# A change to a kernel

A Trainium2 kernel in raw Bass. Each change is traced through the code before it is run; then its result is given, and at the end why.

## The inputs

From the reference program:

~~~python
kernel_name = 'mk_gnn_resnorm_d4_gnn_r8_68a773'
~~~

The reference program's inputs, by name, type and shape:

~~~text
x: float32 [6250, 128]
src: int32 [106250]
dst: int32 [106250]
edge_type_8: int32 [106250]
edge_weight: float32 [106250]
L0_gnn_coef1: float32 [8, 4]
L0_gnn_bases1: float32 [4, 128, 128]
L0_gnn_loopw1: float32 [128, 128]
L0_gnn_bias1: float32 [128]
L0_gnn_coef2: float32 [8, 4]
L0_gnn_bases2: float32 [4, 128, 128]
L0_gnn_loopw2: float32 [128, 128]
L0_gnn_bias2: float32 [128]
L0_gnn_coef3: float32 [8, 4]
L0_gnn_bases3: float32 [4, 128, 128]
L0_gnn_loopw3: float32 [128, 128]
L0_gnn_bias3: float32 [128]
L1_gnn_W: float32 [128, 256]
L1_gnn_b: float32 [128]
L2_gnn_w1: float32 [8, 128, 128]
L2_gnn_sl1: float32 [128, 128]
L2_gnn_b1: float32 [128]
L2_gnn_w2: float32 [8, 128, 128]
L2_gnn_sl2: float32 [128, 128]
L2_gnn_b2: float32 [128]
L3_gnn_W: float32 [128, 256]
L3_gnn_b: float32 [128]
~~~

## The kernel

This version passes the check below. Parts that the changes do not touch are left out, as marked.

~~~python
import concourse.bass as bass
from concourse import mybir
from contextlib import ExitStack
F32 = mybir.dt.float32
BF16 = mybir.dt.bfloat16
I32 = mybir.dt.int32
ALU = mybir.AluOpType
ACT = mybir.ActivationFunctionType
AX = mybir.AxisListType
DVE = mybir.EngineType.DVE
SP = mybir.EngineType.SP
D = 128
N_NODES = 6250
N_EDGES = 106250
N_RELS = 8
N_BASES = 4
WIN = 16
KEYS = WIN * N_RELS
HALF = 8
RING = 2 * HALF
BLOCKS = 8
BLOCK = 104
TILES = BLOCKS * BLOCK
TURNS = TILES // RING
CHUNK = 512
SUB = CHUNK // D
CHUNKS = -(-N_NODES // CHUNK)
NP = CHUNKS * CHUNK
LAST = N_NODES - (CHUNKS - 1) * CHUNK
LAG = 4
PARTS = 3
MAX_PASSES = -(-N_NODES // WIN)
FAR = 100000.0
EPS = 1e-5
BUCKET = 64
BUCKETS = NP // BUCKET
PADS = N_EDGES // D
ROW = D + 2
GROUP = 4
GROUPS = TILES // GROUP
DEEP = 8
ROUNDS = GROUPS // DEEP
SPAN = 2 * BUCKET
TRASH = TILES * D
MAX_SWEEPS = BUCKETS
BLOCK_EDGES = HALF * D
BLOCKS_OF = NP // D
PAD_BUCKET = -(-N_NODES // BUCKET)
NATURAL = KEYS + WIN
THRESHOLDS = NATURAL + D
REL, MEAN = "relational", "mean"
LAYERS = [
    dict(kind=REL, src="x", lin=0, add=("x",), norm=False),
    dict(kind=REL, src="h", lin=1, add=("h",), norm=False),
    dict(kind=REL, src="h", lin=2, add=("h", "x"), norm=True),
    dict(kind=MEAN, mean=0, weighted=True, norm=True),
    dict(kind=REL, src="x", lin=3, add=(), norm=False),
    dict(kind=REL, src="h", lin=4, add=("x",), norm=True),
    dict(kind=MEAN, mean=1, weighted=False, norm=True),
]
REL_BEFORE = [sum(x["kind"] == REL for x in LAYERS[:n]) for n in range(len(LAYERS) + 1)]
MEAN_BEFORE = [sum(x["kind"] == MEAN for x in LAYERS[:n]) for n in range(len(LAYERS) + 1)]
NORM_BEFORE = [sum(x["norm"] for x in LAYERS[:n]) for n in range(len(LAYERS) + 1)]
NORMS = sum(x["norm"] for x in LAYERS)
KEPT_BEFORE = [sum(not x["norm"] for x in LAYERS[:n]) for n in range(len(LAYERS) + 1)]
def chunk_loop(eng, step):
    with eng.Fori(0, CHUNKS // 4) as i:
        for j in range(4):
            step(i * 4 + j, j, i)
    for c in range(CHUNKS // 4 * 4, CHUNKS):
        step(c, c % 4, c // 4)
def edge_passes(eng, P, more, before, turn, opened=None, moved=None):
    with eng.If(more > 0):
        with eng.Fori(0, more) as p:
            if opened:
                opened(p)
            with eng.Fori(0, TURNS) as i:
                turn(i, eng.snap(P * (before * TURNS) + p * TURNS + i))
            if moved:
                moved(p)
def edge_chunks(nc, eng, P, more, before, turn, round_end, step, last):
    def rounds(c):
        start = eng.value_load(round_end[0:1, bass.ds(c, 1)], min_val=0, max_val=TURNS)
        end = eng.value_load(round_end[0:1, bass.ds(c + 1, 1)], min_val=0, max_val=TURNS)
        with eng.If(start < end):
            with eng.Fori(0, end - start) as n:
                i = nc.s_assert_within(start + n, min_val=0, max_val=TURNS - 1,
                                       skip_runtime_bounds_check_because="rounds before end, which is TURNS at most")
                turn(i, eng.snap(P * (before * TURNS) + more * TURNS + i))
        return end
# ... lines 91 to 98 left out
def sum_sweeps(eng, left, turn, moved=None):
    with eng.If(left > 0):
        with eng.Fori(0, left) as p:
            with eng.Fori(0, ROUNDS) as i:
                turn(i, eng.snap(p * ROUNDS + i))
            if moved:
                moved(p)
# ... lines 106 to 118 left out
def is_chunk(c):
    return type(c) is not int or 0 <= c < CHUNKS
def cols(c):
    return bass.ds(c * CHUNK, CHUNK)
def build(nc, x, x_cols, src, src_cols, dst, etype, weight_cols, coefs, bases, loops, rel_ws, mean_ws, biases, mean_biases, out):
    with ExitStack() as ctx:
        def sb(name, shape, dt=F32):
            return ctx.enter_context(nc.sbuf_tensor(name, shape, dt))
        def bank(name):
            return ctx.enter_context(nc.psum_tensor(name, [128, 512], F32))
        def sem(name):
            return ctx.enter_context(nc.semaphore(name))
        tables = [nc.dram_tensor(f"h_table{n}", (NP, D), F32, kind="Internal").ap() for n in range(2)]
        sorted_rows = nc.dram_tensor("sorted_rows", (2 * TILES * D + 4 * D, ROW), F32, kind="Internal").ap()
        bucket_flat = nc.dram_tensor("bucket_flat", (TILES * D,), I32, kind="Internal").ap()
        off_flat = nc.dram_tensor("off_flat", (TILES * D,), I32, kind="Internal").ap()
# ... lines 135 to 137 left out
        nodes = {"x": xT, "h": hT}
        edges_i = sb("edges_i", [D, 3, BLOCKS * D], I32)
        dst_i, type_i = (edges_i[0:BLOCK, n, :].rearrange("p (c e) -> p c e", e=D) for n in range(2))
        srcT_i = edges_i[:, 2, 0:TILES + RING]
# ... lines 142 to 148 left out
        posT = sb("posT", [D, TILES])
        pos_i = sb("pos_i", [D, TILES], I32)
        first_window = sb("first_window", [1, TILES], I32)
        window = sb("window", [1, TILES], I32)
        passes = sb("passes", [1, 2], I32)
        round_end = sb("round_end", [1, CHUNKS + 1], I32)
        tile_i = sb("tile_i", [BLOCK, BLOCKS], I32)
        tile_round = sb("tile_round", [BLOCK, BLOCKS])
        chunk_end = sb("chunk_end", [BLOCK, CHUNKS])
        begun = sb("begun", [BLOCK, CHUNKS, BLOCKS])
        begun_last = sb("begun_last", [BLOCK, CHUNKS])
        chunk_round = sb("chunk_round", [CHUNKS, 1])
        span_row = sb("span_row", [1, 2])
        span_i = sb("span_i", [1, 2], I32)
        ident = sb("ident", [128, 128])
        ones = sb("ones", [128, 128])
        iota = sb("iota", [128, THRESHOLDS + BUCKETS])
        eps = sb("eps", [128, 1])
        lane = sb("lane", [128, 1])
        unused_i = sb("unused_i", [128, 4], I32)
        near_lane = sb("near_lane", [128, 1])
        edge_of = sb("edge_of", [128, GROUPS])
        zero = sb("zero", [128, 2 * BLOCKS_OF])
        basis = sb("basis", [D, 3, N_BASES, D])
# ... lines 173 to 184 left out
        ring = sb("ring", [D, DEEP * GROUP * ROW])
        rows_in = ring[:, 0:RING * D].rearrange("p (s d) -> p s d", d=D)
# ... lines 187 to 197 left out
        bucket_of = edges_i[0:BUCKETS, 0:2, 0:BLOCK_EDGES // 2]
        bucket_hot = ring[0:BUCKETS, RING * D:RING * D + BLOCK_EDGES]
        ranked = ring[0:BUCKETS, RING * D + BLOCK_EDGES:RING * D + 2 * BLOCK_EDGES]
        run = sb("run", [D, BLOCK_EDGES])
        before = run[:, 0:HALF * BUCKETS].rearrange("p (s b) -> p s b", b=BUCKETS)
# ... lines 203 to 235 left out
        SUM = [bank("sum0"), bank("sum1")]
        MSG = [bank("msg0"), bank("msg1")]
        LIN = [bank("lin0"), bank("lin1")]
        IOTA = bank("iota_ps")
        AGG = bank("agg")
        COUNTED = LIN[0]
        consts_set = sem("consts_set")
        src_in, dst_in, type_in, wgt_in = sem("src_in"), sem("dst_in"), sem("type_in"), sem("wgt_in")
        weights_in, late_weights_in = sem("weights_in"), sem("late_weights_in")
        dve_step = sem("dve_step")
        src_cast, key_set, low_set = sem("src_cast"), sem("key_set"), sem("low_set")
        turned_in = sem("turned_in")
        tables_set = sem("tables_set")
        row_read = sem("row_read")
        passes_set = sem("passes_set")
        gathered = [sem(f"gathered{s}") for s in range(RING)]
        onehot_ready = [sem(f"onehot_ready{q}") for q in range(4)]
        summed = [sem(f"summed{q}") for q in range(4)]
        evacuated = [sem(f"evacuated{q}") for q in range(4)]
        messaged = [sem(f"messaged{h}") for h in range(2)]
        added = sem("added")
        pass_moved = sem("pass_moved")
        waits_passed = sem("waits_passed")
        window_set = sem("window_set")
        win_in = [sem(f"win_in{q}") for q in range(4)]
        src_flat_in, flats_set, flats_out = sem("src_flat_in"), sem("flats_set"), sem("flats_out")
        bucket_in = [sem(f"bucket_in{h}") for h in range(2)]
        bucket_used = [sem(f"bucket_used{h}") for h in range(2)]
        rank_step, ranked_set, pos_summed, pos_kept = sem("rank_step"), sem("ranked_set"), sem("pos_summed"), sem("pos_kept")
        totals_set, totals_in = sem("totals_set"), sem("totals_in")
# ... lines 266 to 301 left out
        rows_dma = [sem(f"rows_dma{j}") for j in range(2)]
        back_turned, x_kept = sem("back_turned"), sem("x_kept")
        block = ctx.enter_context(nc.Block())
        X_LOADS = ((0, 3), (3, 6), (6, 9), (9, CHUNKS))
        def dma_before(l, j):
            return l * len(range(j, CHUNKS, 2))
        OPENED = 16
        GATHER_PASS = 16 * TURNS
        def count(P, p, layers_before, i):
            return P * (layers_before * TURNS) + p * TURNS + i
        def apart(eng):
            eng.sem_inc(waits_passed, 1)
        def store(eng, l, c, j):
            eng.wait_ge(rows_ready, c + (l * CHUNKS + 5))
            if l < len(LAYERS) - 1:
                eng.dma_start(tables[l % 2][cols(c), :].rearrange("(k p) d -> p k d", p=D),
                              rows[:, j, :, :]).then_inc(rows_dma[j], 16)
            elif type(c) is int and c == CHUNKS - 1:
                eng.dma_start(out[c * CHUNK:N_NODES, :], rows[0:LAST, j, 0, :]).then_inc(rows_dma[j], 16)
            else:
                eng.dma_start(out[cols(c), :].rearrange("(k p) d -> p k d", p=D),
                              rows[:, j, :, :]).then_inc(rows_dma[j], 16)
        @block.sync
        def _(sp):
            block_of = "(c p e) -> p c e"
            sp.dma_start(dst_i, dst.rearrange(block_of, p=BLOCK, e=D)).then_inc(dst_in, 16)
            sp.dma_start(srcT_i, src_cols).then_inc(src_in, 16)
            sp.dma_start(type_i, etype.rearrange(block_of, p=BLOCK, e=D)).then_inc(type_in, 16)
            for n, (c, c_end) in enumerate(X_LOADS):
                sp.dma_start(xT[:, c * CHUNK:c_end * CHUNK], x_cols[:, c * CHUNK:c_end * CHUNK]).then_inc(x_in[n], 16)
            sp.wait_ge(key_set, 1)
            sp.dma_start(bucket_i, src[0:TILES * D].rearrange(block_of, p=BLOCK, e=D)).then_inc(src_flat_in, 16)
            sp.wait_ge(flats_set, 2)
            sp.dma_start(off_flat.rearrange(block_of, p=BLOCK, e=D), off_i).then_inc(flats_out, 16)
            sp.dma_start(bucket_flat.rearrange(block_of, p=BLOCK, e=D), bucket_i).then_inc(flats_out, 16)
            sp.wait_ge(flats_out, 32)
            def load_flat(row, to, landed, h, first):
                sp.dma_start(to[:, h, :], row[bass.ds(first * D, to.shape[2])].partition_broadcast(to.shape[0]))\
                  .then_inc(landed[h], 16)
            with sp.Fori(0, 2 * TURNS) as n:
                for h in range(2):
                    sp.wait_ge(bucket_used[h], n + 1)
                    load_flat(bucket_flat, bucket_of, bucket_in, h, n * HALF + HALF // 2 * h)
            for h in range(2):
                sp.wait_ge(bucket_used[h], 2 * TURNS + 1)
            P = sp.value_load(passes[0:1, 0:1], min_val=1, max_val=MAX_PASSES)
            l = [x["kind"] for x in LAYERS].index(MEAN)
            for j in range(2):
                sp.wait_ge(rows_dma[j], 16 * dma_before(l, j) + 16)
            with sp.Fori(0, P) as p:
                sp.wait_ge(window_set, p + 1)
                apart(sp)
                with sp.Fori(0, TURNS) as i:
                    k = sp.snap(count(P, p, 0, i))
                    for h in range(2):
                        sp.wait_ge(near_ready[h], k + 1)
                        load_flat(off_flat, near_off, off_in, h, i * RING + HALF * h)
                        _, starts = nc.values_load_multi_w_load_instructions(
                            window[0:1, bass.ds(i * RING + HALF * h, HALF)], engines=[SP], min_val=0,
                            max_val=NP - WIN,
                            skip_runtime_bounds_check_because="starts are destinations, held to NP - WIN on the chip")
                        for s in range(HALF):
                            q = 2 * h + s // 4
                            if s % 4 == 0:
                                sp.wait_ge(expanded[q], k + 1)
                            sp.dma_start(win_rows[:, HALF * h + s, :],
                                         tables[(l - 1) % 2][bass.ds(starts[s], WIN), :]).then_inc(win_in[q], 16)
            sp.wait_ge(all_scattered, P + 1)
            apart(sp)
            sp.wait_ge(groups_set, 1)
            sweeps = sp.value_load(sweeps_i[0:1, 0:1], min_val=1, max_val=MAX_SWEEPS)
            with sp.Fori(0, sweeps) as p:
                n = sp.snap(p * GROUPS)
                for i in range(ROUNDS):
                    for g in range(DEEP):
                        G = DEEP * i + g
                        sp.wait_ge(grouped, n + (G + 1))
                        sp.dma_start(group_in[:, g, :, :].rearrange("p k c -> p (k c)"),
                                     sorted_rows[G * GROUP * D:(G + 1) * GROUP * D, :].rearrange("(p k) c -> p (k c)", k=GROUP))\
                          .then_inc(group_landed[g], 16)
            for j in range(2):
                sp.wait_ge(rows_dma[j], 16 * dma_before(len(LAYERS), j) + 16)
        @block.gpsimd
        def _(pool):
            nc.gpsimd.memset(ident[:, :], 0.0).then_inc(consts_set, 1)
            nc.gpsimd.memset(ones[:, :], 1.0).then_inc(consts_set, 1)
            nc.gpsimd.memset(eps[:, :], EPS).then_inc(consts_set, 1)
            nc.gpsimd.iota(iota[:, 0:KEYS].rearrange("p (r v) -> p r v", v=WIN), [[1, N_RELS], [N_RELS, WIN]],
                           base=0, channel_multiplier=0, allow_small_or_imprecise_dtypes=True).then_inc(consts_set, 1)
            nc.gpsimd.iota(iota[:, KEYS:KEYS + WIN], [[1, WIN]], base=0, channel_multiplier=0,
# ... lines 392 to 410 left out
            pool.wait_ge(src_in, 16)
            pool.wait_ge(passes_set, 1)
            P = pool.value_load(passes[0:1, 0:1], min_val=1, max_val=MAX_PASSES)
            more = pool.value_load(passes[0:1, 1:2], min_val=0, max_val=MAX_PASSES - 1)
            for l, layer in enumerate(LAYERS):
                r, m = REL_BEFORE[l], MEAN_BEFORE[l]
                if layer["kind"] == MEAN:
                    if m == 0:
# ... lines 419 to 421 left out
                        for q in range(4):
                            nc.gpsimd.indirect_dma_start(
                                out=sorted_rows, out_offset=bass.IndirectOffsetOnAxis(ap=unused_i[:, q:q + 1], axis=0),
                                in_=iota[:, 0:ROW], in_offset=None).then_inc(scattered[q], 16)
                        with pool.Fori(0, P) as p:
                            pool.wait_ge(place_set, p + 1)
                            apart(pool)
                            k = pool.snap(count(P, p, 0, 0))
                            for i in range(TURNS):
                                for q in range(4):
# ... lines 432 to 434 left out
                                    for s in range(4 * q, 4 * q + 4):
                                        t = RING * i + s
                                        nc.gpsimd.indirect_dma_start(
                                            out=sorted_rows, out_offset=bass.IndirectOffsetOnAxis(ap=pos_i[:, t:t + 1], axis=0),
                                            in_=scat[:, s, :], in_offset=None).then_inc(scattered[q], 16)
                            for q in range(4):
                                pool.wait_ge(scattered[q], p * (64 * TURNS) + (64 * TURNS + OPENED))
# ... lines 442 to 444 left out
                        with pool.Fori(0, sweeps) as p:
                            n = pool.snap(p * ROUNDS)
                            for i in range(ROUNDS):
                                for g in range(DEEP):
                                    G = DEEP * i + g
# ... lines 450 to 457 left out
                    for j in range(2):
                        pool.wait_ge(rows_dma[j], 16 * dma_before(l, j) + 16)
                    with pool.Fori(0, sweeps) as p:
                        n = pool.snap(sweeps * GROUPS + p * GROUPS)
                        for i in range(ROUNDS):
                            for g in range(DEEP):
                                G = DEEP * i + g
# ... lines 465 to 472 left out
                    continue
                rows_of = x if l == 0 else tables[(l - 1) % 2]
                if l:
                    for j in range(2):
                        pool.wait_ge(rows_dma[j], 16 * dma_before(l, j) + 16)
                with pool.Fori(0, P) as p:
                    pool.sem_inc(pass_opened, 1)
                    k = pool.snap(count(P, p, r, 0))
                    for i in range(TURNS):
                        for h in range(2):
                            pool.wait_ge(summed[2 * h + 1], k + (i + 1))
                            apart(pool)
                            for s in range(HALF * h, HALF * (h + 1)):
                                nc.gpsimd.indirect_dma_start(
                                    out=rows_in[:, s, :], out_offset=None, in_=rows_of[:, :],
                                    in_offset=bass.IndirectOffsetOnAxis(ap=srcT_i[:, i * RING + s:i * RING + s + 1], axis=0),
                                ).then_inc(gathered[s], 16)
                    with pool.If(p < more):
                        pool.wait_ge(summed[3], count(P, p, r, TURNS) + 1)
                        apart(pool)
                        for h in range(2):
                            pool.inc_swdge_sem(gathered[HALF * h:HALF * (h + 1)], [GATHER_PASS] * HALF, mode="sub")
        @block.scalar
        def _(act):
            act.sem_inc(evacuated[2], 1)
# ... lines 498 to 510 left out
            act.wait_ge(src_in, 16)
            act.activation(srcT[:, :], srcT_i, ACT.Copy).then_inc(src_cast, 1)
            for n, (tile, banks) in enumerate(((keyT, SUM), (offT, MSG))):
                for b in range(2):
# ... lines 515 to 525 left out
            def keep_x(stage, c, bank):
                act.wait_ge(back_turned, c + (stage * CHUNKS + 5))
                act.activation(xT[:, cols(c)], bank[:, :], ACT.Copy).then_inc(x_kept, 1)
            def start_acc(layer, c, j):
                act.wait_ge(acc_lin, c + (REL_BEFORE[LAYERS.index(layer)] * CHUNKS + 1))
                act.activation(acc[:, cols(c)], LIN[j % 2][:, :], ACT.Identity,
                               bias=bias[:, layer["lin"]:layer["lin"] + 1]).then_inc(acc_set, 1)
            act.wait_ge(passes_set, 1)
            act.wait_ge(round_ends_set, 1)
            P = act.value_load(passes[0:1, 0:1], min_val=1, max_val=MAX_PASSES)
            more = act.value_load(passes[0:1, 1:2], min_val=0, max_val=MAX_PASSES - 1)
            for l, layer in enumerate(LAYERS):
                rel = layer["kind"] == REL
                r = REL_BEFORE[l]
                if rel:
                    chunk_loop(act, lambda c, j, n: start_acc(layer, c, j))
                    def keep_pos(i):
                        act.wait_ge(pos_summed, i + (r * TURNS + 2))
                        act.activation(posT[:, bass.ds(i * HALF + r * (TURNS * HALF), HALF)], AGG[:, 0:HALF], ACT.Copy)\
                           .then_inc(pos_kept, 1)
                    def evacuate_ranking(i, k):
                        evacuate(i, k)
                        keep_pos(i)
                    def evacuate(i, k):
                        for h in range(2):
                            act.wait_ge(messaged[h], k + 1)
                            for q in (2 * h, 2 * h + 1):
                                act.wait_ge(summed[q], k + 1 + q % 2)
                                act.activation(
                                    sums[:, h, :, 4 * (q % 2):4 * (q % 2) + 4, :].rearrange("p r t v -> p t r v"),
                                    SUM[q % 2][:, :].rearrange("p (t r v) -> p t r v", t=4, v=WIN),
                                    ACT.Copy).then_inc(evacuated[q], 1)
                else:
                    m = MEAN_BEFORE[l]
                    def keep_own(c, n):
                        act.wait_ge(own_turned, n + (c + 1))
                        act.activation(hT[:, cols(c)], SUM[c % 2][:, :], ACT.Copy).then_inc(own_kept, 1)
                    def tags(k, i):
                        for q in range(4):
                            four = bass.ds(i * RING + 4 * q, 4)
                            act.wait_ge(scattered[q], k * 64 + OPENED)
                            act.activation(scat[:, 4 * q:4 * q + 4, D], srcT[:, four], ACT.Copy)
                            act.activation(scat[:, 4 * q:4 * q + 4, D + 1], dstT[:, four], ACT.Copy).then_inc(tagged[q], 1)
                    if m == 0:
                        act.wait_ge(lows_in, 2)
                        with act.Fori(0, P) as p:
                            for c in range(CHUNKS):
                                keep_own(c, p * CHUNKS)
                                with act.Fori(0, TURNS // CHUNKS) as u:
                                    i = u + TURNS // CHUNKS * c
                                    tags(act.snap(count(P, p, 0, i)), i)
                    else:
                        for c in range(CHUNKS):
                            keep_own(c, P * CHUNKS)
                def buffer_free(c, j, n):
                    act.wait_ge(rows_dma[j], n * 16 + (16 * dma_before(l, j) + 16))
                if not layer["norm"]:
                    def rows_out(c, j, n, end):
                        if is_chunk(c - 1):
                            act.wait_ge(turned, c + (l * CHUNKS + 2))
                            buffer_free(c - 1, 1 - j, n if j else n - 1)
                            act.activation(rows[:, 1 - j, :, :].rearrange("p k d -> p (k d)"), LIN[1 - j][:, :],
                                           ACT.Copy).then_inc(rows_ready, 1)
                        if is_chunk(c - 2):
                            store(act, l, c - 2, j)
# ... lines 591 to 595 left out
                def deviate(c, j):
                    act.wait_ge(var_ready, c + (n_norm * CHUNKS + 1))
                    act.activation(std[:, j, :], mv[:, j, :, 1], ACT.Sqrt, bias=eps[:, 0:1]).then_inc(std_ready, 1)
                def norm_step(c, j, n, end):
                    if is_chunk(c - 2):
                        deviate(c - 2, j)
                    if is_chunk(c - 3):
                        store(act, l, c - 3, 1 - j)
                        if not last_layer:
                            keep_x(n_norm, c - 3, AGG)
# ... lines 606 to 612 left out
        def _(pe):
# ... lines 614 to 626 left out
            def turn_table(tile, banks):
                for b in range(2):
                    for c in range(4):
                        last = nc.tensor.transpose(banks[b][:, c * BLOCK:(c + 1) * BLOCK], tile[:, 4 * b + c, :],
                                                   ident[0:BLOCK, 0:BLOCK])
                    last.then_inc(turned_in, 1)
# ... lines 633 to 640 left out
            turn_table(type_f, SUM)
            pe.wait_ge(passes_set, 1)
            turn_table(dst_f, MSG)
            pe.wait_ge(weights_in, 16 * 4)
            nc.tensor.matmul(AGG[:, 0:3 * N_RELS * N_BASES], ones[0:1, :], coef_row[:, :],
                             start=True, stop=True).then_inc(turned_in, 1)
            def back(layer, c, j):
                n = NORM_BEFORE[LAYERS.index(layer)]
                pe.wait_ge(rows_ready, c + (LAYERS.index(layer) * CHUNKS + 5))
                pe.wait_ge(x_kept, c + (n * CHUNKS + 2))
                for s in range(SUB):
                    last = nc.tensor.transpose(AGG[:, s * D:(s + 1) * D], rows[:, j, s, :], ident[:, :])
                last.then_inc(back_turned, 1)
            def own(layer, c, j):
                r = REL_BEFORE[LAYERS.index(layer)]
                pe.wait_ge(acc_set, c + (r * CHUNKS + 1))
                nc.tensor.matmul(LIN[j % 2][:, :], loop_w[:, layer["lin"], :],
                                 nodes[layer["src"]][:, cols(c)], start=True, stop=True).then_inc(acc_lin, 1)
            pe.wait_ge(round_ends_found, 1)
            pe.wait_ge(tables_set, 5)
# ... lines 661 to 666 left out
            P = pe.value_load(passes[0:1, 0:1], min_val=1, max_val=MAX_PASSES)
            more = pe.value_load(passes[0:1, 1:2], min_val=0, max_val=MAX_PASSES - 1)
            for l, layer in enumerate(LAYERS):
                rel = layer["kind"] == REL
                r = REL_BEFORE[l]
                if rel:
# ... lines 673 to 690 left out
                    if layer["lin"] < 3:
                        W = mix_w
                        pe.wait_ge(part, layer["lin"] + 1)
                    else:
                        W = rel_w[:, layer["lin"] - 3, :, :]
# ... lines 696 to 702 left out
                    def opened(p):
                        pe.wait_ge(pass_opened, P * r + p + 1)
                        apart(pe)
                    def sum_pos(i):
                        pe.wait_ge(ranked_set, i + (r * TURNS + 1))
                        pe.wait_ge(pos_kept, i + (r * TURNS + 1))
                        for t in range(HALF):
                            last = nc.tensor.matmul(AGG[:, t:t + 1], ranked[:, t * D:(t + 1) * D], ones[0:BUCKETS, 0:1],
                                                    start=True, stop=True)
                        last.then_inc(pos_summed, 1)
                    def messages_ranking(i, k):
                        messages(i, k)
                        sum_pos(i)
                    def messages(i, k):
                        for h in range(2):
                            for q in (2 * h, 2 * h + 1):
                                pe.wait_ge(onehot_ready[q], k + 1)
                                pe.wait_ge(evacuated[(q + 2) % 4], k + 1)
                                for t in range(4):
                                    pe.wait_ge(gathered[4 * q + t], i * 16 + (GATHER_PASS * r + 16))
                                    last = nc.tensor.matmul(SUM[q % 2][:, t * KEYS:(t + 1) * KEYS], rows_in[:, 4 * q + t, :],
                                                            onehot[:, 4 * q + t, :], start=True, stop=True)
                                last.then_inc(summed[q], 1)
                            for q in (2 * h, 2 * h + 1):
                                pe.wait_ge(evacuated[q], k + 1 + h)
                            pe.wait_ge(added, k * RING + HALF * h + HALF)
                            for n in range(N_RELS):
                                last = nc.tensor.matmul(MSG[h][:, 0:HALF * WIN], W[:, n, :],
                                                        sums[:, h, n, :, :].rearrange("p t v -> p (t v)"),
                                                        start=(n == 0), stop=(n == N_RELS - 1))
                            last.then_inc(messaged[h], 1)
                else:
                    pe.wait_ge(x_kept, 2 + CHUNKS * NORM_BEFORE[l])
                    m = MEAN_BEFORE[l]
                    def own_rows(c, n):
                        pe.wait_ge(own_kept, n + (c + 1))
                        apart(pe)
                        rows_of = SUM[c % 2]
                        nc.tensor.matmul(rows_of[:, :].rearrange("p (s d) -> p s d", d=D), ones_bf[:, :],
                                         bias_parts[:, m * D:(m + 1) * D].unsqueeze(1).broadcast_to([PARTS, SUB, D]),
                                         start=True, stop=False)
                        for s in range(SUB):
                            at = c * CHUNK + s * D
                            last = nc.tensor.matmul(rows_of[:, s * D:(s + 1) * D], xT[:, at:at + D], mean_wT[:, m, 0, :],
                                                    start=False, stop=(s == SUB - 1))
                        last.then_inc(own_turned, 1)
# ... lines 749 to 806 left out
                def mix_sums(c, j):
                    pe.wait_ge(agg_ready, m * CHUNKS + c + 1)
                    pe.wait_ge(rows_ready, c + (l * CHUNKS + 3))
                    for s in range(SUB):
                        at = c * CHUNK + s * D
                        last = nc.tensor.matmul(LIN[j][:, s * D:(s + 1) * D], acc[:, at:at + D], mean_wT[:, m, 1, :],
                                                start=True, stop=True)
                    last.then_inc(turned, 1)
                def turn(c, j):
                    pe.wait_ge(y_ready, c + (r * CHUNKS + 1))
                    pe.wait_ge(rows_ready, c + (l * CHUNKS + 3))
                    for s in range(SUB):
                        last = nc.tensor.transpose(LIN[j][:, s * D:(s + 1) * D], y[:, j, s * D:(s + 1) * D], ident[:, :])
                    last.then_inc(turned, 1)
                def rel_step(c, j, n, end):
                    if is_chunk(c - 1):
                        turn(c - 1, 1 - j)
                    if layer["norm"] and is_chunk(c - 3):
                        back(layer, c - 3, 1 - j)
                def mean_step(c, j, end):
                    if is_chunk(c - 1):
                        mix_sums(c - 1, 1 - j)
                    if l < len(LAYERS) - 1 and is_chunk(c - 3):
                        back(layer, c - 3, 1 - j)
# ... lines 831 to 839 left out
        def _(dve):
            steps_done = [0]
            def link(ins):
                steps_done[0] += 1
                ins.then_inc(dve_step, 1)
                dve.wait_ge(dve_step, steps_done[0])
# ... lines 846 to 876 left out
            nc.vector.tensor_scalar(passes[:, :], span_i[:, :], WIN.bit_length() - 1, None,
                                    ALU.logical_shift_right).then_inc(passes_set, 1)
            dve.wait_ge(type_in, 16)
            link(nc.vector.tensor_copy(type_f[:, :, :], type_i[:, :, :]))
# ... lines 881 to 895 left out
            dve.wait_ge(round_ends_set, 1)
            dve.wait_ge(passes_set, 1)
            dve.wait_ge(row_read, 1)
            dve.wait_ge(src_cast, 1)
            dve.wait_ge(lanes_set, 5)
            P = dve.value_load(passes[0:1, 0:1], min_val=1, max_val=MAX_PASSES)
            more = dve.value_load(passes[0:1, 1:2], min_val=0, max_val=MAX_PASSES - 1)
            for l, layer in enumerate(LAYERS):
# ... lines 904 to 971 left out
                def onehots(h, i, k):
                    dve.wait_ge(summed[2 * h + 1], k + 1)
                    each = [D, 4, KEYS]
                    for q in (2 * h, 2 * h + 1):
                        nc.vector.tensor_tensor(onehot[:, 4 * q:4 * q + 4, :], IOTA[:, 0:KEYS].unsqueeze(1).broadcast_to(each),
                                                keyT[:, bass.ds(i * RING + 4 * q, 4)].unsqueeze(2).broadcast_to(each),
                                                ALU.is_equal).then_inc(onehot_ready[q], 1)
                def adds(h, i, k):
                    _, starts = nc.values_load_multi_w_load_instructions(
                        window[0:1, bass.ds(i * RING + HALF * h, HALF)], engines=[DVE], min_val=0, max_val=NP - WIN,
                        skip_runtime_bounds_check_because="starts are destinations, held to NP - WIN on the chip")
                    dve.wait_ge(messaged[h], k + 2)
                    for s in range(HALF):
                        dve.wait_ge(added, k * RING + (RING + HALF * h + s))
                        at = bass.ds(starts[s], WIN)
                        nc.vector.tensor_tensor(acc[:, at], MSG[h][:, s * WIN:(s + 1) * WIN], acc[:, at],
                                                ALU.add).then_inc(added, 1)
# ... lines 989 to 1006 left out
                def rank(i):
                    n = dve.snap(i + r * TURNS)
                    half = BLOCK_EDGES // 2
                    for h in range(2):
                        dve.wait_ge(bucket_in[h], n * 16 + 16)
                        nc.vector.tensor_scalar(bucket_hot[:, h * half:(h + 1) * half], bucket_of[:, h, :], lane[0:BUCKETS, 0:1],
                                                None, ALU.is_equal).then_inc(bucket_used[h], 1)
                    for h in range(2):
                        dve.wait_ge(bucket_used[h], n + 2)
                        dve.wait_ge(rank_step, n * 2 + (h + 1))
                        hot = bucket_hot[:, h * half:(h + 1) * half]
# ... lines 1018 to 1026 left out
                def settle(i):
                    each = [D, HALF, BUCKETS]
                    for h in range(2):
# ... lines 1030 to 1039 left out
                        nc.vector.scalar_tensor_tensor(posT[:, at], starts_of[:, HALF * h:HALF * (h + 1)], -1.0, posT[:, at],
                                                       ALU.add, ALU.add).then_inc(settle_step, 1)
                def sources():
                    for c in range(BLOCKS):
                        ins = nc.vector.tensor_scalar(since[0:BLOCK, c * BLOCK:(c + 1) * BLOCK], ident[0:BLOCK, 0:BLOCK],
# ... lines 1045 to 1070 left out
                def nears(h, k):
                    dve.wait_ge(off_in[h], k * 16 + 16)
                    dve.wait_ge(expanded[2 * h + 1], k + 1)
                    nc.vector.tensor_scalar(nearT[:, h, :], near_off[:, h, :], near_lane[0:WIN, 0:1], None,
                                            ALU.is_equal).then_inc(near_ready[h], 1)
# ... lines 1076 to 1091 left out
                def scales(h, i, k):
                    for q in (2 * h, 2 * h + 1):
                        dve.wait_ge(expanded[q], k + 2)
                        dve.wait_ge(scattered[q], k * 64 + OPENED)
                        nc.vector.tensor_tensor(scat[:, 4 * q:4 * q + 4, 0:D], MSG[q % 2][:, :].rearrange("p (t d) -> p t d", d=D),
                                                wgtT[:, bass.ds(i * RING + 4 * q, 4)].unsqueeze(2).broadcast_to([D, 4, D]),
                                                ALU.mult).then_inc(scaled[q], 1)
# ... lines 1099 to 1119 left out
                def sweep_end(p, m):
                    nc.vector.tensor_scalar(groups_at[:, :], groups_at[:, :], float(SPAN), float(NP - SPAN),
                                            ALU.add, ALU.min).then_inc(sweep_moved, 1)
                    nc.vector.tensor_scalar(IOTA[:, NATURAL:NATURAL + D], IOTA[:, NATURAL:NATURAL + D], float(SPAN), None,
                                            ALU.add).then_inc(sweep_moved, 1)
                    dve.wait_ge(sweep_moved, left * (2 * m) + p * 2 + 2)
                    apart(dve)
                if rel:
                    def opened(p):
                        onehots(0, 0, dve.snap(count(P, p, r, 0)))
                        dve.wait_ge(acc_set, 2 + CHUNKS * (r + 1))
                    def turn(i, k):
                        onehots(1, i, k)
                        adds(0, i, k)
                        with dve.If(i < TURNS - 1):
                            onehots(0, nc.s_assert_within(i + 1, min_val=1, max_val=TURNS - 1,
                                                          skip_runtime_bounds_check_because="the condition above"), k + 1)
                        adds(1, i, k)
                    def moved(p):
                        nc.vector.tensor_scalar(window[:, :], window[:, :], float(WIN), float(NP - WIN),
                                                ALU.add, ALU.min).then_inc(pass_moved, 1)
                        nc.vector.tensor_scalar(IOTA[:, 0:KEYS], IOTA[:, 0:KEYS], float(KEYS), None, ALU.add)\
                          .then_inc(pass_moved, 1)
                        dve.wait_ge(pass_moved, more * (2 * r) + p * 2 + 2)
                        apart(dve)
                else:
                    m = MEAN_BEFORE[l]
                    if m == 0:
# ... lines 1148 to 1157 left out
                        for j in range(2):
                            dve.wait_ge(rows_dma[j], 16 * dma_before(l, j) + 16)
                        with dve.Fori(0, P) as p:
                            dve.wait_ge(all_scattered, p + 1)
# ... lines 1162 to 1175 left out
                            dve.wait_ge(place_step, p * 6 + 6)
                            dve.wait_ge(expanded[3], count(P, p, 0, TURNS - 1) + 2)
                            nc.vector.tensor_scalar(window[:, :], window[:, :], float(WIN), float(NP - WIN),
                                                    ALU.add, ALU.min).then_inc(window_set, 1)
# ... lines 1180 to 1202 left out
                def columns(c, j, end):
                    dve.wait_ge(added, P * (r * TILES) + more * TILES + end * RING + RING)
                    dve.wait_ge(turned, c + (l * CHUNKS + 1))
                    if not layer["norm"] and not (type(c) is int and c < 2):
# ... lines 1207 to 1218 left out
                def keep(c, j):
                    dve.wait_ge(y_ready, c + (r * CHUNKS + 1))
                    apart(dve)
                    nc.vector.tensor_copy(hT[:, cols(c)], y[:, j, :]).then_inc(y_kept, 1)
                def moments(c, j):
                    dve.wait_ge(turned, c + (l * CHUNKS + 3))
                    for s in range(SUB):
                        ins = nc.vector.bn_stats(stats[:, j, s, :], LIN[j][:, s * D:(s + 1) * D])
                    ins.then_inc(stats_done, 1)
                def variances(c, j):
                    dve.wait_ge(stats_done, c + (n_norm * CHUNKS + 1))
                    apart(dve)
                    for s in range(SUB):
                        ins = nc.vector.bn_aggr(mv[:, j, s, :], stats[:, j, s, :])
                    ins.then_inc(var_ready, 1)
                def normalise(c, j, n):
                    dve.wait_ge(std_ready, c + (n_norm * CHUNKS + 1))
                    nc.vector.reciprocal(rstd[:, j, :], std[:, j, :]).then_inc(rstd_done, 1)
                    dve.wait_ge(rows_dma[j], n * 16 + (16 * dma_before(l, j) + 16))
                    dve.wait_ge(back_turned, n_norm * CHUNKS + 4 if l == len(LAYERS) - 1 else c + (n_norm * CHUNKS + 3))
                    dve.wait_ge(rstd_done, c + (n_norm * CHUNKS + 1))
                    for s in range(SUB):
                        new = (LIN[j] if rel else y[:, j, :])[:, s * D:(s + 1) * D]
                        ins = nc.vector.tensor_scalar(rows[:, j, s, :], new, mv[:, j, s, 0:1],
                                                      rstd[:, j, s:s + 1], ALU.subtract, ALU.mult)
                    ins.then_inc(rows_ready, 1)
                def rel_step(c, j, n, end):
                    if is_chunk(c):
                        columns(c, j, end)
                    if not layer["norm"]:
                        if is_chunk(c - 1):
                            keep(c - 1, 1 - j)
                        return
                    if is_chunk(c - 1):
                        moments(c - 1, 1 - j)
                        variances(c - 1, 1 - j)
                    if is_chunk(c - 2):
                        normalise(c - 2, j, n - 1)
                def mean_step(c, j, end):
                    if is_chunk(c):
                        dve.wait_ge(group_added, sweeps * (m * GROUPS) + left * GROUPS + end * DEEP + DEEP)
                        dve.sem_inc(agg_ready, 1)
                    if is_chunk(c - 1):
                        combine(c - 1, 1 - j)
                        variances(c - 1, 1 - j)
                    if is_chunk(c - 2):
                        normalise(c - 2, j, (c - 2) // 2)
                if rel:
                    def turn_ranking(i, k):
                        onehots(1, i, k)
                        rank(i)
                        adds(0, i, k)
                        with dve.If(i < TURNS - 1):
                            onehots(0, nc.s_assert_within(i + 1, min_val=1, max_val=TURNS - 1,
                                                          skip_runtime_bounds_check_because="the condition above"), k + 1)
                        adds(1, i, k)
                    def turn_settling(i, k):
                        turn(i, k)
                        settle(i)
# ... lines 1278 to 1286 left out
def kernel(x, src, dst, edge_type_8, edge_weight,
# ... lines 1288 to 1297 left out
    def padded(edges, value):
        return _np.concatenate([edges, _np.full(TILES * D - N_EDGES, value, edges.dtype)])
    def by_tile(edges):
        return edges.reshape(-1, D).T
    sources = padded(_np.asarray(src), 0)
    sources = _np.concatenate([sources, sources[0:RING * D]])
# ... lines 1304 to 1321 left out
    operands = [nc.dram_tensor(name, array.shape, _mybir.dt.from_np(array.dtype), kind="ExternalInput").ap()
                for name, array in arrays.items()]
    out = nc.dram_tensor("out_0_dram", (N_NODES, D), _mybir.dt.float32, kind="ExternalOutput").ap()
# ... lines 1325 to 1328 left out
~~~

## The check

Each version is built for the chip and then run in the instruction-level simulator with its race detector on. The run must end, and the outputs must be finite and agree with the reference within bounds. A version can fail by a data race, a semaphore race, a deadlock, NaN or inf, wrong values, a read of memory that it has not written, or a refusal by the build. The simulator fills memory that was never written with NaN and refuses most reads of bytes that still belong to an earlier tile.

## Change 1, to the kernel above

~~~diff
--- before.py
+++ after.py
@@ -18,6 +18,7 @@
 KEYS = WIN * N_RELS
 HALF = 8
 RING = 2 * HALF
+LENT = 16
 BLOCKS = 8
 BLOCK = 104
 TILES = BLOCKS * BLOCK
@@ -160,6 +161,7 @@
         chunk_round = sb("chunk_round", [CHUNKS, 1])
         span_row = sb("span_row", [1, 2])
         span_i = sb("span_i", [1, 2], I32)
+        lent_i = sb("lent_i", [1, 2, LENT], I32)
         ident = sb("ident", [128, 128])
         ones = sb("ones", [128, 128])
         iota = sb("iota", [128, THRESHOLDS + BUCKETS])
@@ -249,6 +251,8 @@
         row_read = sem("row_read")
         passes_set = sem("passes_set")
         gathered = [sem(f"gathered{s}") for s in range(RING)]
+        lent_in = [sem(f"lent_in{h}") for h in range(2)]
+        lent_landed = [sem(f"lent_landed{h}") for h in range(2)]
         onehot_ready = [sem(f"onehot_ready{q}") for q in range(4)]
         summed = [sem(f"summed{q}") for q in range(4)]
         evacuated = [sem(f"evacuated{q}") for q in range(4)]
@@ -329,6 +333,47 @@
             sp.dma_start(type_i, etype.rearrange(block_of, p=BLOCK, e=D)).then_inc(type_in, 16)
             for n, (c, c_end) in enumerate(X_LOADS):
                 sp.dma_start(xT[:, c * CHUNK:c_end * CHUNK], x_cols[:, c * CHUNK:c_end * CHUNK]).then_inc(x_in[n], 16)
+            sp.wait_ge(passes_set, 1)
+            P = sp.value_load(passes[0:1, 0:1], min_val=1, max_val=MAX_PASSES)
+            more = sp.value_load(passes[0:1, 1:2], min_val=0, max_val=MAX_PASSES - 1)
+            def lent_sources(h, i):
+                sp.dma_start(lent_i[:, h, :], src[bass.ds((i * RING + (HALF * h + HALF - 1)) * D + (D - LENT), LENT)]
+                             .rearrange("(o e) -> o e", o=1)).then_inc(lent_in[h], 16)
+            def lent_opened():
+                for h in range(2):
+                    lent_sources(h, 0)
+            def lent_rows(l, i, p):
+                r = REL_BEFORE[l]
+                k = sp.snap(count(P, p, r, i))
+                for h in range(2):
+                    sp.wait_ge(lent_in[h], k * 16 + P * (16 * r) + p * 16 + 16)
+                    sp.wait_ge(summed[2 * h + 1], k + 1)
+                    apart(sp)
+                    for part_of in range(0, LENT, 8):
+                        _, sources = nc.values_load_multi_w_load_instructions(
+                            lent_i[0:1, h, part_of:part_of + 8], engines=[SP], min_val=0, max_val=N_NODES - 1,
+                            skip_runtime_bounds_check_because="sources are numbers of nodes")
+                        for e in range(8):
+                            sp.dma_start(rows_in[D - LENT + part_of + e:D - LENT + part_of + e + 1, HALF * h + HALF - 1, :],
+                                         (x if l == 0 else tables[(l - 1) % 2])[bass.ds(sources[e], 1), :]).then_inc(lent_landed[h], 16)
+                    lent_sources(h, i + 1)
+            def lent_passes(l):
+                with sp.If(more > 0):
+                    with sp.Fori(0, more) as p:
+                        lent_opened()
+                        with sp.Fori(0, TURNS) as i:
+                            lent_rows(l, i, p)
+            def lent_turns(l):
+                if l:
+                    for j in range(2):
+                        sp.wait_ge(rows_dma[j], 16 * dma_before(l, j) + 16)
+                lent_passes(l)
+                lent_opened()
+                with sp.Fori(0, TURNS) as i:
+                    lent_rows(l, i, more)
+            lent_passes(0)
+            lent_opened()
+            lent_rows(0, 0, more)
             sp.wait_ge(key_set, 1)
             sp.dma_start(bucket_i, src[0:TILES * D].rearrange(block_of, p=BLOCK, e=D)).then_inc(src_flat_in, 16)
             sp.wait_ge(flats_set, 2)
@@ -338,14 +383,25 @@
             def load_flat(row, to, landed, h, first):
                 sp.dma_start(to[:, h, :], row[bass.ds(first * D, to.shape[2])].partition_broadcast(to.shape[0]))\
                   .then_inc(landed[h], 16)
-            with sp.Fori(0, 2 * TURNS) as n:
-                for h in range(2):
-                    sp.wait_ge(bucket_used[h], n + 1)
-                    load_flat(bucket_flat, bucket_of, bucket_in, h, n * HALF + HALF // 2 * h)
+            for l in range(2):
+                if l:
+                    for j in range(2):
+                        sp.wait_ge(rows_dma[j], 16 * dma_before(l, j) + 16)
+                    lent_passes(l)
+                    lent_opened()
+                    lent_rows(l, 0, more)
+                with sp.Fori(0, TURNS) as i:
+                    n = sp.snap(i + l * TURNS)
+                    for h in range(2):
+                        sp.wait_ge(bucket_used[h], n + 1)
+                        load_flat(bucket_flat, bucket_of, bucket_in, h, n * HALF + HALF // 2 * h)
+                    with sp.If(i < TURNS - 1):
+                        lent_rows(l, nc.s_assert_within(i + 1, min_val=1, max_val=TURNS - 1,
+                                                        skip_runtime_bounds_check_because="the condition above"), more)
             for h in range(2):
                 sp.wait_ge(bucket_used[h], 2 * TURNS + 1)
-            P = sp.value_load(passes[0:1, 0:1], min_val=1, max_val=MAX_PASSES)
-            l = [x["kind"] for x in LAYERS].index(MEAN)
+            lent_turns(2)
+            l = MEAN_BEFORE.index(1) - 1
             for j in range(2):
                 sp.wait_ge(rows_dma[j], 16 * dma_before(l, j) + 16)
             with sp.Fori(0, P) as p:
@@ -379,6 +435,8 @@
                         sp.dma_start(group_in[:, g, :, :].rearrange("p k c -> p (k c)"),
                                      sorted_rows[G * GROUP * D:(G + 1) * GROUP * D, :].rearrange("(p k) c -> p (k c)", k=GROUP))\
                           .then_inc(group_landed[g], 16)
+            lent_turns(4)
+            lent_turns(5)
             for j in range(2):
                 sp.wait_ge(rows_dma[j], 16 * dma_before(len(LAYERS), j) + 16)
         @block.gpsimd
@@ -483,9 +541,10 @@
                             pool.wait_ge(summed[2 * h + 1], k + (i + 1))
                             apart(pool)
                             for s in range(HALF * h, HALF * (h + 1)):
+                                held_by = D - LENT if s % HALF == HALF - 1 else D
                                 nc.gpsimd.indirect_dma_start(
-                                    out=rows_in[:, s, :], out_offset=None, in_=rows_of[:, :],
-                                    in_offset=bass.IndirectOffsetOnAxis(ap=srcT_i[:, i * RING + s:i * RING + s + 1], axis=0),
+                                    out=rows_in[0:held_by, s, :], out_offset=None, in_=rows_of[:, :],
+                                    in_offset=bass.IndirectOffsetOnAxis(ap=srcT_i[0:held_by, i * RING + s:i * RING + s + 1], axis=0),
                                 ).then_inc(gathered[s], 16)
                     with pool.If(p < more):
                         pool.wait_ge(summed[3], count(P, p, r, TURNS) + 1)
@@ -720,6 +779,8 @@
                                 pe.wait_ge(evacuated[(q + 2) % 4], k + 1)
                                 for t in range(4):
                                     pe.wait_ge(gathered[4 * q + t], i * 16 + (GATHER_PASS * r + 16))
+                                    if 4 * q + t in (HALF - 1, RING - 1):
+                                        pe.wait_ge(lent_landed[h], k * (16 * LENT) + 16 * LENT)
                                     last = nc.tensor.matmul(SUM[q % 2][:, t * KEYS:(t + 1) * KEYS], rows_in[:, 4 * q + t, :],
                                                             onehot[:, 4 * q + t, :], start=True, stop=True)
                                 last.then_inc(summed[q], 1)
~~~

### Trace

1. The hunks, in order.
 - `LENT = 16` is new.
 - `lent_i` [1, 2, 16] I32 is new, with 64 bytes for each h.
 - Semaphores `lent_in[h]` and `lent_landed[h]` are new.
 - SP: `P` and `more` are loaded after `passes_set`. New helpers `lent_sources`, `lent_opened`, `lent_rows`, `lent_passes` and `lent_turns` are added. Layer 0's passes and round 0 are issued before the `key_set` wait.
 - SP: the bucket loop over 2 * TURNS is split into two layers of TURNS, with `lent_rows` interleaved. `lent_turns(2)` follows, and the mean layer's `l` is recomputed.
 - SP: `lent_turns(4)` and `lent_turns(5)` come after the group loads.
 - Pool: gathers of slots 7 and 15 cover partitions 0:112 only.
 - PE: a wait on `lent_landed[h]` is added before the matmuls of slots 7 and 15.

2. Shapes and bounds. TILES = 832, RING = 16, TURNS = 52. `lent_sources(h, i)` reads 16 indices from tile `i*16 + 8h + 7`, elements 112..127. With i = 52 and h = 1 the end is (832 + 15)*128 + 128 = 108544. The kernel appends `sources[0:RING * D]`, so the length is 106496 + 2048 = 108544, which just fits if that array is `src`. The operand table is left out, but the existing `src[0:TILES * D]` slice agrees with a longer array. The destination `rows_in[112 + part_of + e : +1, 8h + 7, :]` covers partitions 112..127, exactly what `held_by = 112` drops. A DMA may address a single partition. Coverage closes.

3. Does `lent_landed` count correctly? Each h and turn issues 2 * 8 = 16 DMAs, each +16, so 256. PE waits `k * 256 + 256`. At k = 0 that is 256; at k = 26 it is 6912; at k = 51 it is 13312. Could DMAs of the next turn fill the count early? SP issues turn k+1 only after `summed[2 * h + 1]` reaches k+2. That increment comes from the matmul group behind PE's own wait on this semaphore. Only one batch is in flight, so this closes.

4. Is the overwrite of `rows_in` ordered against PE's reads? Pool waits `summed[2h+1] >= k + (i+1)` with k at i = 0. SP waits the same number, with i already in its k. PE reads slot 7 in q = 1 and slot 15 in q = 3, which are the very groups that increment `summed[1]` and `summed[3]`. This closes.

5. Tables. For l > 0 SP waits both `rows_dma[j]` at `16 * dma_before(l, j) + 16`, the same level as Pool before its gathers. In `lent_turns(4)` this also puts the writes behind the mean layer's use of `ring` as `group_in`, since those rows were stored only after the groups were consumed. `MEAN_BEFORE` = [0,0,0,0,1,1,1,2], so `index(1) - 1` = 3, the first mean layer, unchanged. The name `x` is free for the tensor because the comprehension using it is gone.

6. Can the bucket interleave hang for more = 0? SP's round 0 waits `summed[1]` and `summed[3]` at 1. Pool's first gathers wait on the same level, so it is a starting credit. In loop trip i, SP loads both bucket halves for n = i, then runs `lent_rows(i + 1)`, which needs PE's turn i. PE's turn i needs lent rows i, already issued, and onehots. DVE does `onehots(1, i, k)` before `rank(i)`, and `rank(i)`'s loads are already issued. At trip 51 the `If` skips the lent part. No cycle appears. For more > 0, `lent_passes(0)` stands ahead of `src_flat_in`'s load. Whether DVE needs that load before layer 0's passes depends on `flats`, which is left out, so nothing is concluded from it.

7. `lent_in` counts. One pass issues 1 load in `lent_opened` plus 52 from `lent_rows`, so 53 for each h. Pass p of relational layer r starts after 53*(P*r + p) loads. The wait is 16*(P*r*52 + p*52 + i + P*r + p + 1), so it asks for load i + 1 of this pass on top of everything earlier. For P = 1, layer 0: i = 0 waits 16, i = 26 waits 432, i = 51 waits 832. Layer 1, i = 0 waits 52*16 + 16 + 16 = 864 = 54*16. The arithmetic is consistent, and no wait can pass with a load missing.

8. Which wait orders successive writes of `lent_i[:, h, :]`? Inside a pass, each `lent_sources(h, i + 1)` follows a wait for load i + 1 of the pass and the register loads that consume it, all on SP. The prior load has landed, so the middle of a pass closes.

9. What happens at the end of a pass? Turn 51 waits 832, reads, and issues `lent_sources(h, 52)`, load number 53. No `lent_rows` uses it. With P = 1, SP then runs bucket trip 51 (waits `bucket_used`, loads), enters `for l in range(2)` with l = 1, waits `rows_dma`, skips `lent_passes(1)`, and calls `lent_opened()`. That issues load 54 into the same 64 bytes. The last `lent_in[0]` level waited was 832 = 52*16, while load 53 brings it to 848. The next wait, for 864, comes after load 54 has been issued.

10. Does another wait cover load 53? `bucket_used`, `rows_dma` and `summed` come from chains in which nothing waits on `lent_in` for load 53 (848); SP is its only waiter. Does sharing the SP queue order the two DMAs? The Trainium skill's DMA page says two DMAs through the same engine are not ordered, and that the available ordering is the completion semaphore. As far as waits on `lent_in` go, two writes to `lent_i[0, h, :]` therefore have nothing between them.

11. Do equal bytes save it? The wrap `sources[0:RING * D]` makes the i = 52 indices equal to those of i = 0, so values would come out right in either order. The two accesses are still unordered writes to the same memory. The same pair occurs before `lent_turns(2)`, (4) and (5), and back to back between passes when more > 0.

12. Weighing. Row coverage, table ordering, `lent_landed` and the more = 0 bucket interleave all close. The hang for more > 0 rests on unseen lines. What remains is the unused load at each pass end followed by `lent_opened` into the same buffer. It occurs for every P, first at the layer 0 to layer 1 change if more = 0. The forecast is a data race on `lent_i`. The doubt is that the first DMA has long finished in simulated time, and a detector going by time might not object.

Verdict before the run: it fails with a data race (chance of passing: 30 in 100).

### Result

The version failed with a data race.

~~~text
RaceCondition: Single-core race (core 0)
WRITE(lent_i) without proper synchronization with prior op WRITE(lent_i) that updates lent_in1 to 3392, but this WRITE only waited on lent_in1 >= 3376. Both are SDMA packets (numbered per (queue, engine) ring, over the whole run, in the order their producers registered them): prior is packets on HWDGE queue of SP (qSPDynamicHW) engines 0 (#8441 on engine 0); current is packets on HWDGE queue of SP (qSPDynamicHW) engines 0 (#8443 on engine 0): same ring (engine 0), but no packet from #8441 up to (not including) #8443 carries DMB or WB, and a bit on the later packet itself orders nothing before  [cut]
Prior Instruction I-3962 :  SP DMACopy out=[dt.int32@lent_i_set+16:[[32, 1], [1, 16]], R64[SP_bcreg0_lo:SP_bcreg0_hi]] in=[dt.int32@in_src_dram_set:R[SP_tmp_3960][[16, 1], [1, 16]], R64[SP_bcreg0_lo:SP_bcreg0_hi]] queue=qSPDynamicHW mode=Copy oob_is_err=True cce_op=AluOpType.bypass single_packet=False ant_dge_precooked=True  update:S[lent_in1]+=16
Current Instruction I-4266 :  SP DMACopy out=[dt.int32@lent_i_set+16:[[32, 1], [1, 16]]] in=[dt.int32@in_src_dram_set+2032:[[16, 1], [1, 16]]] queue=qSPDynamicHW mode=Copy oob_is_err=True cce_op=AluOpType.bypass single_packet=False ant_dge_precooked=True  update:S[lent_in1]+=16
~~~

## Trying a fix

Trace steps 9 and 10 found this. The level 3392 is 4 * 53 * 16, and 3376 is one load less. I-3962 is load 53 of `lent_sources(h, i + 1)`; I-4266 is `lent_opened`, at element 2032 of `src`. The repair tried here waits for load 53 first.

~~~diff
--- before.py
+++ after.py
@@ -340,6 +340,8 @@
                 sp.dma_start(lent_i[:, h, :], src[bass.ds((i * RING + (HALF * h + HALF - 1)) * D + (D - LENT), LENT)]
                              .rearrange("(o e) -> o e", o=1)).then_inc(lent_in[h], 16)
-            def lent_opened():
+            LENT_PASS = 16 * (TURNS + 1)
+            def lent_opened(r, p):
                 for h in range(2):
+                    sp.wait_ge(lent_in[h], P * (r * LENT_PASS) + p * LENT_PASS)
                     lent_sources(h, 0)
             def lent_rows(l, i, p):
@@ -361,5 +363,5 @@
                 with sp.If(more > 0):
                     with sp.Fori(0, more) as p:
-                        lent_opened()
+                        lent_opened(REL_BEFORE[l], p)
                         with sp.Fori(0, TURNS) as i:
                             lent_rows(l, i, p)
@@ -369,9 +371,9 @@
                         sp.wait_ge(rows_dma[j], 16 * dma_before(l, j) + 16)
                 lent_passes(l)
-                lent_opened()
+                lent_opened(REL_BEFORE[l], more)
                 with sp.Fori(0, TURNS) as i:
                     lent_rows(l, i, more)
             lent_passes(0)
-            lent_opened()
+            lent_opened(0, more)
             lent_rows(0, 0, more)
             sp.wait_ge(key_set, 1)
@@ -389,5 +391,5 @@
                         sp.wait_ge(rows_dma[j], 16 * dma_before(l, j) + 16)
                     lent_passes(l)
-                    lent_opened()
+                    lent_opened(REL_BEFORE[l], more)
                     lent_rows(l, 0, more)
                 with sp.Fori(0, TURNS) as i:
@@ -438,4 +440,6 @@
             lent_turns(4)
             lent_turns(5)
+            for h in range(2):
+                sp.wait_ge(lent_in[h], P * (REL_BEFORE[-1] * LENT_PASS))
             for j in range(2):
                 sp.wait_ge(rows_dma[j], 16 * dma_before(len(LAYERS), j) + 16)
~~~

Each `lent_opened` now waits for 848 * (P * r + p), every load issued before it, so both halves of `lent_i` are at rest when they are written again. Those loads need no other engine, so the wait cannot deadlock. The final wait covers the last unused load. The new level is zero at the first opening. The remaining risk is a fault in the last relational layer, which the failed run did not finish. Chance of passing: 82 in 100.

The patched version passed the check.

The run confirms that waiting for every earlier `lent_in` load before an opening clears the race; the patched version was not run on a chip. The patch cures the fault and gives up the overlap of load 53 with the next opening. The final wait guards no rewrite, and no run tested it alone. Another place to mend is `lent_sources(h, i + 1)`, by not issuing it on the last turn. A pass would then issue 52 loads, so the terms `P * (16 * r) + p * 16` in the wait of `lent_rows` would have to go, or SP would wait for loads that never come. That version was not run.

## Why change 1 failed

The deciding rule, in the message and on the Trainium skill's DMA page, is that one SP ring orders no two writes without a completion wait.

Before the change there was no such list buffer: the gathers into `rows_in` took all their indices from `srcT_i`, loaded once and waited for by `src_in`.

On a chip the data would likely be unharmed (not run). The wrap `sources[0:RING * D]` gives both loads equal bytes, and the next wait, 3408 = 213 × 16, needs both loads landed. That the wrapped array is `src` is not printed, though the slice bounds require it.

The trace in hindsight. The forecast was right. Steps 9 and 10 decided it.

Step 5 is false in "The name `x` is free for the tensor because the comprehension using it is gone": a Python 3 comprehension has its own scope, so `x` was the tensor either way.

The pair in step 12, "first at the layer 0 to layer 1 change if more = 0", is not the one reported. The message names the fourth pass end; why earlier ends went unreported is not shown. With P = 1 (likely, P is not printed), that is the change from layer 4 to layer 5. SP then issues bucket or group loads between each earlier unused load and the next opening, and none between layers 4 and 5, so step 10's "nothing between them" is shown by the run only for the reported pair.

For the reported pair, the result answers step 12's doubt that a detector going by time might not object. Step 5's ring argument rests on left-out lines, those that define `group_in` and consume its groups, and step 6's case of more > 0 on `flats`. Step 2 leaned on an `src` binding not printed. The pass of the patched version does not settle the case of more > 0 if P is 1.

To carry over. When a loop prefetches one item ahead by DMA, count loads issued against loads waited for at the last trip. Then check that some wait orders the final unused load before the next opening writes the same buffer, even if the bytes are equal and the queue is the same.
